# A change to a kernel

A Trainium2 kernel in raw Bass. Each change is traced through the code before it is run; then its result is given, and at the end why.

## The inputs

From the reference program:

~~~python
kernel_name = 'mk_seq_postln_d1_jaxref_r4_e1f632'
~~~

The reference program's inputs, by name, type and shape:

~~~text
L0_attn_X: float32 [8, 1024, 256]
L0_attn_W_Q: float32 [256, 256]
L0_attn_W_K: float32 [256, 256]
L0_attn_W_V: float32 [256, 256]
L0_ffn_w_gate: float32 [704, 256]
L0_ffn_w_up: float32 [704, 256]
L0_ffn_w_down: float32 [256, 704]
~~~

## The kernel

This version passes the check below. Parts that the changes do not touch are left out, as marked.

~~~python
from contextlib import ExitStack
import concourse.bass as bass
from concourse import mybir
F32 = mybir.dt.float32
F32R = mybir.dt.float32r
ALU = mybir.AluOpType
ACT = mybir.ActivationFunctionType
AX_X = mybir.AxisListType.X
NB = 8
L = 1024
D = 256
F = 704
P = 128
QB = 16
NT = L // P
TILES = NB * NT
DH = D // P
CW = 512
FC = 6
FP = FC * P
FH = F // 2
LAST = F - (FC - 1) * P
GAMMA = 0.9
EPS = 1e-5
DTW = 2 * L - P
MAGIC = 2.0 ** 22
SUBNORMAL = 1.5
FLOOR = SUBNORMAL * MAGIC
TIES_DOWN = 1.0 + 2.0 ** -22
MIN_SCALE = 1e-12
X_STEP = {1: 0, 5: 1}
K_STEP = {2: 0, 6: 1}
V_STEP = {3: 0, 7: 1}
Q_STEP = {4: 0, 0: 1}
LAG = 5
class Batch:
    def __init__(self, b, reg=None):
        self.b, self.reg = b, reg
    def lin(self, k, c):
        return k * self.b + c if self.reg is None else self.reg * k + (k + c)
    def odd(self, plus=0):
        return (self.b + plus) % 2 if self.reg is None else (self.reg + (1 + plus)) % 2
    def has_next(self):
        return self.reg is not None or 0 <= self.b < NB - 1
class Tile:
    def __init__(self, batch, j, lag):
        self.batch, self.off, self.lag = batch, j - lag, lag
        self.slot = (j - lag) % NT
    def n(self, k=1, c=0):
        return self.batch.lin(NT * k, k * self.off + c)
    def ok(self):
        return self.batch.reg is not None or 0 <= NT * self.batch.b + self.off < TILES
def wait(eng, sem, value):
    if not isinstance(value, int) or value > 0:
        eng.wait_ge(sem, value)
def build(nc, x, xt, wq, wk, wv, wg, wu, wd, decay, rope, ident_in, out):
# ... lines 57 to 59 left out
    with ExitStack() as ctx:
        def sb(name, shape, dt=F32):
            return ctx.enter_context(nc.sbuf_tensor(name, shape, dt))
        def ps(name, shape):
            return ctx.enter_context(nc.psum_tensor(name, shape, F32))
        def sem(name):
            return ctx.enter_context(nc.semaphore(name))
# ... lines 67 to 70 left out
        wd_h = sb("wd_h", [P, FC, D], F32R)
# ... lines 72 to 83 left out
        xqt_l = sb("xqt_l", [P, DH, P], F32R)
        ht_h = sb("ht_h", [P, FC, P], F32R)
        ht_l = sb("ht_l", [P, FC, P], F32R)
        ident = sb("ident_sb", [P, P])
        decay_t = sb("decay_t", [P, DTW])
# ... lines 89 to 98 left out
        th = sb("th", [P, 2, FH])
        h = sb("h", [P, 2, FP])
        he = sb("he", [P, F])
        r2 = sb("r2", [P, D])
        yout = sb("yout", [P, D])
# ... lines 104 to 114 left out
        nm2 = sb("nm2", [P, 1])
        xsc = sb("xsc", [P, 3, D // QB])
        hsc = sb("hsc", [P, 3, F // QB])
        mhalf = sb("mhalf", [P, 1])
        ps_s = ps("ps_s", [P, 2, CW])
        ps_t = ps("ps_t", [P, 2, 4, P])
        ps_g = ps("ps_g", [P, 2, CW])
        ps_o = ps("ps_o", [P, CW])
        ps_y = ps("ps_y", [P, CW])
        ps_xqt = ps_y[:, D:2 * D].rearrange("p (h n) -> p h n", h=DH)
        xin_in = sem("xin_in")
        xres_in = sem("xres_in")
# ... lines 127 to 129 left out
        wqkv_arrived = [sem("wk_arrived"), sem("wq_arrived"), sem("wv_arrived")]
        w_arrived = [sem("w_arrived%d" % n) for n in range(FC + 2)]
        out_stored = sem("out_stored")
        s_done = sem("s_done")
# ... lines 134 to 137 left out
        ht_done = sem("ht_done")
        y_done = sem("y_done")
        k_done = sem("k_done")
        q_done = sem("q_done")
        v_done = sem("v_done")
        wt_done = sem("wt_done")
        exp_done = sem("exp_done")
        pth_done = sem("pth_done")
        xqth_done = sem("xqth_done")
        hth_done = sem("hth_done")
        xth_done = sem("xth_done")
        tanh_done = sem("tanh_done")
        kqh_done = sem("kqh_done")
        vh_done = sem("vh_done")
        habs_done = sem("habs_done")
        xabs_done = sem("xabs_done")
        wqkvh_done = sem("wqkvh_done")
        wth_done = sem("wth_done")
        pad_zero = sem("pad_zero")
        max_done = sem("max_done")
        ptl_done = sem("ptl_done")
        rinv_done = sem("rinv_done")
        r1_done = sem("r1_done")
        st1_done = sem("st1_done")
        mv1_done = sem("mv1_done")
        ve1_done = sem("ve1_done")
        x1_done = sem("x1_done")
        xmax_done = sem("xmax_done")
        xscale_done = sem("xscale_done")
        xinv_done = sem("xinv_done")
        xshift_done = sem("xshift_done")
        xgrid_done = sem("xgrid_done")
        xqtl_done = sem("xqtl_done")
        silu_done = sem("silu_done")
        h_done = sem("h_done")
        hmax_done = sem("hmax_done")
        hscale_done = sem("hscale_done")
# ... lines 175 to 190 left out
        wqkvl_done = sem("wqkvl_done")
        wtl_done = sem("wtl_done")
        wquant_done = sem("wquant_done")
        mhalf_set = sem("mhalf_set")
        decayed = sem("decayed")
# ... lines 196 to 201 left out
        hn_done = sem("hn_done")
        hgrid_done = sem("hgrid_done")
        hq_done = sem("hq_done")
        wn_done = sem("wn_done")
        block = ctx.enter_context(nc.Block())
        def run_batches(eng, step, after_step=None):
            for j in range(NT):
                step(Batch(0), j)
                if after_step is not None:
                    after_step(j)
            with eng.Fori(0, NB - 2) as i:
                for j in range(NT):
                    step(Batch(None, i), j)
            for j in range(NT + LAG):
                step(Batch(NB - 1), j)
        def rotation(batch, j):
            if j in K_STEP and batch.has_next():
                return 1, K_STEP[j], 1, 2 * K_STEP[j]
            if j == 0:
                return 0, 1, 0, 3
            if j in Q_STEP and batch.has_next() and j > 0:
                return 0, 0, 1, 1
            return None
        def values_chunk(batch, j):
            return V_STEP.get(j) if batch.has_next() else None
        def projecting(batch, j):
            return rotation(batch, j) is not None or values_chunk(batch, j) is not None
        WR = FC + 2
        WG = FC + 3
# ... lines 231 to 238 left out
        def w_rows(n):
            return LAST if n == FC - 1 else P
        def w_values(n):
            return w_buffers[n][0:w_rows(n), 0:2 * D if n < FC else F]
        def w_magnitude(n):
            return w_magnitudes[n % 2][0:w_rows(n), 0:2 * D if n < FC else F]
        def w_scale(n):
            return w_scales[n % 3][0:w_rows(n), :, 0:(2 * D if n < FC else F) // QB]
        def w_bank(g):
            return (ps_y if g % 2 else ps_o)[:].rearrange("p (a n) -> p a n", a=4)
        @block.sync
        def _(sp):
            def load_chunk(batch, q):
                if batch.reg is None:
                    src = x_chunks[batch.lin(2, q)]
                else:
                    src = x_chunks[bass.ds(batch.lin(2, q), 1)].rearrange("o p a n -> (o p) a n")
                sp.dma_start(xin[:], src).then_inc(xin_in, 16)
            def tile_of(dram, tile):
                if tile.batch.reg is None:
                    return dram[tile.n()]
                return dram[bass.ds(tile.n(), 1)].rearrange("o p d -> (o p) d")
            def load_weights(n):
                if n < FC:
                    for g, w in enumerate((wg, wu)):
                        sp.dma_start(w_values(n)[:, g * D:(g + 1) * D], w[n * P:n * P + w_rows(n), :])\
                            .then_inc(w_arrived[n], 16)
                else:
                    a = n - FC
                    sp.dma_start(w_values(n), wd[a * P:(a + 1) * P, :]).then_inc(w_arrived[n], 16)
            sp.dma_start(ident[:], ident_in).then_inc(ident_arrived, 16)
            load_chunk(Batch(0), 0)
            sp.dma_start(rope_t[:], rope[0]).then_inc(rope_in, 16)
            load_weights(0)
            load_weights(1)
            sp.wait_ge(xtl_done, 1)
            load_chunk(Batch(0), 1)
            load_weights(2)
            load_weights(3)
            sp.wait_ge(rotmul_done, 4)
            sp.dma_start(rope_t[:], rope[1]).then_inc(rope_in, 16)
            sp.wait_ge(xtl_done, 2)
            load_weights(4)
            load_weights(5)
            sp.wait_ge(rot_done, 4)
            load_weights(6)
            load_weights(7)
            sp.wait_ge(wt_done, 2)
            sp.dma_start(decay_t[:], decay).then_inc(decay_arrived, 16)
            def step(batch, j):
                t = Tile(batch, j, 0)
                if t.ok():
                    wait(sp, r1_done, t.n())
                    sp.dma_start(xres[:], tile_of(x_tiles, t)).then_inc(xres_in, 16)
                if j in (0, 2) and batch.has_next():
                    wait(sp, xtl_done, batch.lin(2, 2 + j // 2))
                    if j == 0 and batch.reg is None:
                        sp.wait_ge(wt_done, FC)
                    load_chunk(batch, 2 + j // 2)
                if j == 1 and batch.has_next():
                    wait(sp, rotmul_done, batch.lin(8, 8))
                    sp.dma_start(rope_t[:], rope[0]).then_inc(rope_in, 16)
                if j == 5 and batch.has_next():
                    wait(sp, rotmul_done, batch.lin(8, 8 + 4))
                    sp.dma_start(rope_t[:], rope[1]).then_inc(rope_in, 16)
                t = Tile(batch, j, LAG)
                if t.ok():
                    wait(sp, y2_done, t.n(1, 1))
                    sp.dma_start(tile_of(out_tiles, t), yout[:]).then_inc(out_stored, 16)
            run_batches(sp, step)
            sp.wait_ge(out_stored, 16 * TILES)
        @block.tensor
        def _(pe):
            def product(dst, terms, last_inc, start=True, stop=True):
                n = len(terms)
                for i, (a_h, a_l, b_h, b_l) in enumerate(terms):
                    pe.matmul(dst, a_h, b_h, start=(start and i == 0), stop=False)
                    pe.matmul(dst, a_h, b_l, start=False, stop=False)
                    mm = pe.matmul(dst, a_l, b_h, start=False, stop=(stop and i == n - 1))
                if last_inc is not None:
                    mm.then_inc(last_inc, 1)
            def transposes(dst, sources, done):
                for i, src in enumerate(sources):
                    r = src.shape[0]
                    mm = pe.transpose(dst[:, i, 0:r], src, ident[0:r, 0:r])
                mm.then_inc(done, 1)
            def project(which, done):
                for m in range(2):
                    cols = slice(which * D + m * P, which * D + (m + 1) * P)
                    product(ps_g[:, m, :],
                            [(wqkv_h[:, a, cols], wqkv_l[:, a, cols], xt_h[:, a, :], xt_l[:, a, :])
                             for a in range(DH)], done if m == 1 else None)
            def values(bank):
                for n in range(4):
                    rows = slice(n * P, (n + 1) * P)
                    product(bank[:, n // 2, (n % 2) * D:(n % 2 + 1) * D],
                            [(xt_h[:, a, rows], xt_l[:, a, rows], wqkv_h[:, a, 2 * D:], wqkv_l[:, a, 2 * D:])
                             for a in range(DH)], v_done if n % 2 else None)
            def weight_transposes(g):
                if g < FC:
                    pe.wait_ge(wquant_done, g + 1)
                    sources = [w_values(g)[:, m * P:(m + 1) * P] for m in range(4)]
                else:
                    pe.wait_ge(wquant_done, WR)
                    pe.wait_ge(pad_zero, 1)
                    sources = [h[:, a, c * P:(c + 1) * P] for c in (2 * (g - FC), 2 * (g - FC) + 1) for a in range(2)]
                if g >= 2:
                    pe.wait_ge(wtl_done, g - 1)
                if g == 6:
                    pe.wait_ge(r1_done, 1)
                transposes(w_bank(g), sources, wt_done)
            pe.wait_ge(wqkvl_done, 1)
            pe.wait_ge(xtl_done, 1)
            project(1, k_done)
            pe.wait_ge(wqkvl_done, 3)
            values(ps_s)
            pe.wait_ge(rotmul_done, 2)
            project(0, q_done)
            pe.wait_ge(xtl_done, 2)
            pe.wait_ge(vl_done, 1)
            values(ps_s)
            pe.wait_ge(rotmul_done, 4)
            project(1, k_done)
# ... lines 362 to 364 left out
            def scores(batch, j, kc):
                def key(t, a, kc):
                    return t[:, bass.ds(batch.odd() * (DH * L) + (a * L + kc * CW), CW)]
                cols = slice((j % 4) * P, (j % 4 + 1) * P)
                product(ps_s[:, kc, :],
                        [(q_h[:, j // 4, a, cols], q_l[:, j // 4, a, cols], key(k_h, a, kc), key(k_l, a, kc))
                         for a in range(DH)], s_done if kc == 1 else None)
            def gate_up(r):
                for g in range(2):
                    cols = slice(r * FH, (r + 1) * FH)
                    product(ps_g[:, g, 0:FH],
                            [(xqt_h[:, a, :], xqt_l[:, a, :], wgu_h[:, a, g, cols], wgu_l[:, a, g, cols])
                             for a in range(DH)], gu_done if g == 1 else None)
            def step(batch, j):
# ... lines 379 to 392 left out
                    wait(pe, h_done, dn.n(2, 2))
                    if not dn.ok():
                        pe.wait_ge(rotmul_done, 6)
                        pe.wait_ge(vl_done, 2)
                        wait(pe, rotmul_done, 8 if j else 6)
                if rot is not None:
                    which, c, on, _ = rot
                    wait(pe, xtl_done, batch.lin(2, 2 * on + c + 1))
                    project(which, k_done if which else q_done)
                if c_v is not None:
                    wait(pe, xtl_done, batch.lin(2, 2 + c_v + 1))
                    values(ps_g)
                if now.ok():
                    scores(batch, j, 1)
                if gu.ok():
                    wait(pe, xq_done, gu.n(1, 1))
                    wait(pe, r2_done, fin.n())
                    if isinstance(gu.n(), int) and gu.n() == 0:
                        pe.wait_ge(wtl_done, WG)
                    transposes(ps_xqt, [xv[:, a * P:(a + 1) * P] for a in range(DH)], xqt_done)
                if prev.ok():
                    vb = -1 if j == 0 else 0
                    wait(pe, ptl_done, prev.n(2, 1))
                    wait(pe, vl_done, batch.lin(2, 2 * vb + 2))
                    wait(pe, r1_done, prev.n())
                    if isinstance(prev.n(), int) and prev.n() == 0:
                        pe.wait_ge(wtl_done, 5)
                    def val(t, n):
                        return t[:, bass.ds(batch.odd(vb) * (NT * D) + n * D, D)]
                    def over_keys(tiles):
                        return [(pt_h[:, n, :], pt_l[:, n, :], val(v_h, n), val(v_l, n)) for n in tiles]
                    product(ps_o[:, 0:D], over_keys(range(NT // 2)), None, stop=False)
                    wait(pe, ptl_done, prev.n(2, 2))
                    product(ps_o[:, 0:D], over_keys(range(NT // 2, NT)), o_done, start=False)
                if gu.ok():
                    wait(pe, xqtl_done, gu.n(1, 1))
                    wait(pe, h_done, gu.n(2, 0))
                    if rot is not None:
                        wait(pe, rotmul_done, batch.lin(8, 8 * rot[2] + 2 * rot[3] + 2))
                    if c_v is not None:
                        wait(pe, vl_done, batch.lin(2, 2 + c_v + 1))
                    gate_up(0)
                if fin.ok():
                    wait(pe, htl_done, fin.n(2, 2))
                    wait(pe, r2_done, fin.n())
                    if gu.ok():
                        wait(pe, xqtl_done, gu.n(1, 1))
                    product(ps_y[:, 0:D], [(ht_h[:, n, :], ht_l[:, n, :], wd_h[:, n, :], wd_l[:, n, :])
                                           for n in range(FC)], y_done)
                if dn.ok():
                    wait(pe, hq_done, dn.n(1, 1))
                    if prev.ok():
                        wait(pe, ptl_done, prev.n(2, 2))
                    transposes(ps_t[:, 0], [h[:, dn.slot % 2, n * P:(n + 1) * P] for n in range(4)], ht_done)
                    transposes(ps_t[:, 1], [h[:, dn.slot % 2, n * P:(n + 1) * P] for n in range(4, FC)], ht_done)
                if gu.ok():
                    wait(pe, h_done, gu.n(2, 1))
                    gate_up(1)
            def after_step(j):
                for g in {0: (2, 3, 4, 5), 1: range(6, WG)}.get(j, ()):
                    weight_transposes(g)
            run_batches(pe, step, after_step)
        @block.scalar
        def _(act):
            def xt_high():
                nc.scalar.copy(xt_h[:], xin[:]).then_inc(xth_done, 1)
            def v_high(odd, c, i):
                nc.scalar.copy(v_h[:, bass.ds(odd * (NT * D) + (c * 4 + 2 * i) * D, 2 * D)], ps_g[:, i, :])\
                    .then_inc(vh_done, 1)
            def rotated_high(which, odd, c, src=rot_buffers[0]):
                if which:
                    for a in range(DH):
                        ins = nc.scalar.copy(k_h[:, bass.ds(odd * (DH * L) + (a * L + c * CW), CW)],
                                             src[:, a, :])
                else:
                    ins = nc.scalar.copy(q_h[:, c], src)
                ins.then_inc(kqh_done, 1)
            def weight_magnitude(n):
                act.wait_ge(wn_done, n + 1)
                if n >= 2:
                    act.wait_ge(wgrid_done, n - 1)
                nc.scalar.activation(w_magnitude(n), w_values(n), ACT.Abs, scale=MAGIC).then_inc(wabs_done, 1)
            def weight_high(g):
                act.wait_ge(wt_done, g + 1)
                if g < FC:
                    r = w_rows(g)
                    dst = wgu_h[:, :, :, g * P:g * P + r].rearrange("p a g n -> p g a n")
                    src = w_bank(g).rearrange("p (g a) n -> p g a n", g=2)[:, :, :, 0:r]
                else:
                    m = g - FC
                    dst = wd_h[:, 2 * m:2 * m + 2, :].rearrange("p c (a n) -> p c a n", a=2)
                    src = w_bank(g).rearrange("p (c a) n -> p c a n", c=2)
                nc.scalar.copy(dst, src).then_inc(wth_done, 1)
            def first_rotated(n, which, c, src=rot_buffers[0]):
                act.wait_ge(rot_done, 2 * n)
                rotated_high(which, 0, c, src)
# ... lines 489 to 518 left out
            def probs_high(tile, g):
                wait(act, pt_done, tile.n(2, g + 1))
                nc.scalar.copy(pt_h[:, 4 * g:4 * g + 4, :], ps_t[:, g]).then_inc(pth_done, 1)
            def step(batch, j):
                now, prev, gu, dn, _, end = (Tile(batch, j, lag) for lag in range(6))
                def tanh(tile, r):
                    wait(act, gu_done, tile.n(2, r + 1))
                    wait(act, h_done, tile.n(2, r - 1))
                    if isinstance(tile.n(), int) and tile.n() == 0:
                        act.wait_ge(wgrid_done, WR)
                    nc.scalar.activation(th[:, r, :], ps_g[:, 0, 0:FH], ACT.Tanh, scale=0.5).then_inc(tanh_done, 1)
                if dn.ok():
# ... lines 531 to 534 left out
                if gu.ok():
                    wait(act, xn_done, gu.n(1, 1))
                    wait(act, xgrid_done, gu.n())
                    nc.scalar.activation(xe[:], xv[:], ACT.Abs, scale=MAGIC).then_inc(xabs_done, 1)
                if prev.ok():
                    probs_high(prev, 1)
                turned = rotation(batch, j - 1)
                urgent = j == NT - 1
                def high_of_turned():
                    which, c, on, n = turned
                    wait(act, rot_done, batch.lin(8, 8 * on + 2 * n + 2))
                    wait(act, s_done, batch.lin(NT, 4 if which == 0 and on else 0))
                    rotated_high(which, batch.odd(on), c)
                if turned is not None and urgent:
                    high_of_turned()
                def h_magnitude():
                    if dn.ok():
                        wait(act, hn_done, dn.n(1, 1))
                        wait(act, hgrid_done, dn.n())
                        if isinstance(dn.n(), int) and dn.n() == 0:
                            act.wait_ge(wgrid_done, WR)
                        nc.scalar.activation(he[:], h[:, dn.slot % 2, 0:F], ACT.Abs).then_inc(habs_done, 1)
                c = values_chunk(batch, j)
                if c is not None:
                    wait(act, o_done, batch.lin(NT, 0))
                    for i in range(2):
                        wait(act, v_done, batch.lin(4, 4 + 2 * c + i + 1))
                        v_high(batch.odd(1), c, i)
                def x1_high():
                    if gu.ok():
                        wait(act, xqt_done, gu.n(1, 1))
                        wait(act, gu_done, gu.n(2, 0))
                        nc.scalar.copy(xqt_h[:], ps_xqt).then_inc(xqth_done, 1)
                if projecting(batch, j):
                    h_magnitude()
                    x1_high()
                else:
                    x1_high()
                def exponential():
                    if now.ok():
                        wait(act, max_done, now.n(1, 1))
                        wait(act, pt_done, now.n(2, 0))
                        wait(act, rinv_done, now.n(1, -1))
                        if j == 0 and batch.b == 0 and batch.reg is None:
                            act.wait_ge(wqkvl_done, 2)
                        nc.scalar.activation(prob[:], ps_s[:].rearrange("p a n -> p (a n)"), ACT.Exp,
                                             bias=nmax[:, now.slot % 2:now.slot % 2 + 1], scale=1.0,
                                             accum_out=esum[:, now.slot % 2:now.slot % 2 + 1])\
                            .then_inc(exp_done, 1)
                if j in X_STEP and batch.has_next():
# ... lines 585 to 601 left out
                if dn.ok():
                    wait(act, y_done, dn.n())
                    wait(act, ht_done, dn.n(2, 1))
                    nc.scalar.copy(ht_h[:, 0:4, :], ps_t[:, 0]).then_inc(hth_done, 1)
                    wait(act, ht_done, dn.n(2, 2))
                    nc.scalar.copy(ht_h[:, 4:FC, :], ps_t[:, 1, 0:2]).then_inc(hth_done, 1)
            def after_step(j):
                if j == 0:
                    weight_high(2)
                    weight_high(3)
                    weight_magnitude(6)
                    weight_magnitude(7)
                    weight_high(4)
                    weight_high(5)
                elif j == 1:
                    for g in range(6, WG):
                        weight_high(g)
            run_batches(act, step, after_step)
        @block.vector
        def _(dve):
            tt = nc.vector.tensor_tensor
            stt = nc.vector.scalar_tensor_tensor
            def blocks(t):
                return t.rearrange("p (n k) -> p n k", k=QB)
            def v_low(batch, c, i):
                wait(dve, vh_done, batch.lin(4, 4 + 2 * c + i + 1))
                at = bass.ds(batch.odd(1) * (NT * D) + (c * 4 + 2 * i) * D, 2 * D)
                ins = tt(v_l[:, at], ps_g[:, i, :], v_h[:, at].bitcast(F32), ALU.subtract)
                if i == 1:
                    ins.then_inc(vl_done, 1)
            def rot_mul(w, i, dst=rot_buffers):
                tab = rope_t[:, 2 * w + i, :].unsqueeze(1).to_broadcast([P, 2, CW])
                tt(dst[i], ps_g[:], tab, ALU.mult).then_inc(rotmul_done, 1)
            def block_max(src, sc, done):
                nc.vector.tensor_reduce(sc[:, 2, :], blocks(src), AX_X, ALU.max,
                                        apply_absolute_value=True).then_inc(done, 1)
            def block_scales(sc, done, sign=1):
                nc.vector.tensor_scalar(sc[:, 1, :], sc[:, 2, :], TIES_DOWN / 6.0, MIN_SCALE, ALU.mult, ALU.max)
                nc.vector.tensor_scalar(sc[:, 0, :], sc[:, 2, :], sign / 6.0, sign * MIN_SCALE, ALU.mult,
                                        ALU.max if sign > 0 else ALU.min)\
                    .then_inc(done, 1)
            def reciprocals(sc, done):
                nc.vector.reciprocal(sc[:, 1, :], sc[:, 1, :]).then_inc(done, 1)
            def probs_low(tile, g):
                wait(dve, pth_done, tile.n(2, g + 1))
                tt(pt_l[:, 4 * g:4 * g + 4, :], ps_t[:, g], pt_h[:, 4 * g:4 * g + 4, :].bitcast(F32),
                   ALU.subtract).then_inc(ptl_done, 1)
            def h_low(tile, g):
                lo, n = ((0, 4), (4, 2))[g]
                wait(dve, hth_done, tile.n(2, g + 1))
                tt(ht_l[:, lo:lo + n, :], ps_t[:, g, 0:n], ht_h[:, lo:lo + n, :].bitcast(F32),
                   ALU.subtract).then_inc(htl_done, 1)
            def magic(e, done):
                nc.vector.tensor_scalar(e, e, SUBNORMAL, MAGIC, ALU.max, ALU.mult).then_inc(done, 1)
            def weight_units(rounds):
                for n in rounds:
                    dve.wait_ge(w_arrived[n], 32 if n < FC else 16)
                    if n >= 3:
                        dve.wait_ge(wquant_done, n - 2)
                    block_max(w_values(n), w_scale(n), hmax_done)
                for n in rounds:
                    dve.wait_ge(hmax_done, n + 1)
                    block_scales(w_scale(n), hscale_done, -1)
                for n in rounds:
                    dve.wait_ge(hscale_done, n + 1)
                    reciprocals(w_scale(n), hinv_done)
                for n in rounds:
                    if n >= 2:
                        continue
                    v, sc = w_values(n), w_scale(n)
                    dve.wait_ge(hinv_done, n + 1)
                    tt(blocks(v), blocks(v), sc[:, 1, :].unsqueeze(2).to_broadcast([v.shape[0], sc.shape[2], QB]),
                       ALU.mult).then_inc(wn_done, 1)
            def weight_grid(rounds):
                for n in rounds:
                    dve.wait_ge(wabs_done, n + 1)
                    stt(out=w_values(n), in0=w_magnitude(n), scalar=FLOOR, in1=w_values(n), op0=ALU.max,
                        op1=ALU.add).then_inc(wshift_done, 1)
                for n in rounds:
                    dve.wait_ge(wshift_done, n + 1)
                    stt(out=w_values(n), in0=w_magnitude(n), scalar=FLOOR, in1=w_values(n), op0=ALU.max,
                        op1=ALU.subtract).then_inc(wgrid_done, 1)
            def weight_low(g):
                dve.wait_ge(wth_done, g + 1)
                if g < FC:
                    r = w_rows(g)
                    dst = wgu_l[:, :, :, g * P:g * P + r].rearrange("p a g n -> p g a n")
                    hi = wgu_h[:, :, :, g * P:g * P + r].rearrange("p a g n -> p g a n")
                    src = w_bank(g).rearrange("p (g a) n -> p g a n", g=2)[:, :, :, 0:r]
                else:
                    m = g - FC
                    dst = wd_l[:, 2 * m:2 * m + 2, :].rearrange("p c (a n) -> p c a n", a=2)
                    hi = wd_h[:, 2 * m:2 * m + 2, :].rearrange("p c (a n) -> p c a n", a=2)
                    src = w_bank(g).rearrange("p (c a) n -> p c a n", c=2)
                tt(dst, src, hi.bitcast(F32), ALU.subtract).then_inc(wtl_done, 1)
            def first_rotation(n, which, dst=rot_buffers):
                dve.wait_ge(rope_in, 16 * (1 if n < 3 else 2))
                dve.wait_ge(k_done if which else q_done, 2 if n == 3 else 1)
                if n == 3:
                    dve.wait_ge(kql_done, 1)
                rot_mul(which, 0, dst)
                rot_mul(which, 1, dst)
            def first_values_low(c):
                dve.wait_ge(vh_done, 2 * c + 2)
                at = slice(c * 4 * D, (c + 1) * 4 * D)
                tt(v_l[:, at], ps_s[:].rearrange("p a n -> p (a n)"), v_h[:, at].bitcast(F32), ALU.subtract)\
                    .then_inc(vl_done, 1)
            nc.vector.memset(h[:, :, F:FP], 0.0).then_inc(pad_zero, 1)
            def weight_low_qkv(n):
                src, at = ((prob[:, 0:2 * D], slice(D, 2 * D)), (prob[:, 2 * D:4 * D], slice(0, D)),
                           (th_flat[:, 0:2 * D], slice(2 * D, 3 * D)))[n]
                dve.wait_ge(wqkvh_done, n + 1)
                tt(wqkv_l[:, :, at], src.rearrange("p (a n) -> p a n", a=DH), wqkv_h[:, :, at].bitcast(F32),
                   ALU.subtract).then_inc(wqkvl_done, 1)
            weight_low_qkv(0)
            dve.wait_ge(xth_done, 1)
            tt(xt_l[:], xin[:], xt_h[:].bitcast(F32), ALU.subtract).then_inc(xtl_done, 1)
            weight_low_qkv(1)
            weight_units((0, 1))
            weight_low_qkv(2)
            first_rotation(1, 1)
            first_values_low(0)
            first_rotation(2, 0, rot_borrowed)
            dve.wait_ge(xth_done, 2)
            tt(xt_l[:], xin[:], xt_h[:].bitcast(F32), ALU.subtract).then_inc(xtl_done, 1)
            weight_grid((0, 1))
            weight_units((2, 3))
            first_values_low(1)
            first_rotation(3, 1)
            dve.wait_ge(rotmul_done, 6)
            tt(rot_a[:, 0, :], rot_a[:, 0, :], rot_b[:, 1, :], ALU.subtract).then_inc(rot_done, 1)
            tt(rot_a[:, 1, :], rot_a[:, 1, :], rot_b[:, 0, :], ALU.add).then_inc(rot_done, 1)
            weight_grid((2, 3))
            dve.wait_ge(kqh_done, 3)
            for a in range(DH):
                at = slice(a * L + CW, a * L + 2 * CW)
                ins = tt(k_l[:, at], rot_a[:, a, :], k_h[:, at].bitcast(F32), ALU.subtract)
            ins.then_inc(kql_done, 1)
            weight_low(0)
# ... lines 741 to 743 left out
            def step(batch, j):
                now, prev, gu, dn, fin, end = (Tile(batch, j, lag) for lag in range(6))
                rot, c_v = rotation(batch, j), values_chunk(batch, j)
                def silu(tile, r):
                    wait(dve, tanh_done, tile.n(2, r + 1))
                    stt(out=th[:, r, :], in0=th[:, r, :], scalar=1.0, in1=ps_g[:, 0, 0:FH],
                        op0=ALU.add, op1=ALU.mult).then_inc(silu_done, 1)
                    wait(dve, silu_done, tile.n(2, r + 1))
                    wait(dve, ht_done, tile.n(2, -2))
                    if isinstance(tile.n(), int) and tile.n() < 2:
                        dve.wait_ge(wt_done, WG)
                    stt(out=h[:, tile.slot % 2, r * FH:(r + 1) * FH], in0=th[:, r, :], scalar=0.5,
                        in1=ps_g[:, 1, 0:FH], op0=ALU.mult, op1=ALU.mult).then_inc(h_done, 1)
                if dn.ok():
                    silu(dn, 1)
                hv = h[:, dn.slot % 2, 0:F]
                def h_max():
                    if dn.ok():
                        wait(dve, h_done, dn.n(2, 2))
                        wait(dve, hq_done, dn.n())
                        block_max(hv, hsc, hmax_done)
                def h_scales():
                    if dn.ok():
                        wait(dve, hmax_done, dn.n(1, WR + 1))
                        block_scales(hsc, hscale_done)
                def h_reciprocals():
                    if dn.ok():
                        wait(dve, hscale_done, dn.n(1, WR + 1))
                        reciprocals(hsc, hinv_done)
                def x_shift():
                    if gu.ok():
                        wait(dve, xabs_done, gu.n(1, 1))
                        stt(out=xv[:], in0=xe[:], scalar=FLOOR, in1=xv[:], op0=ALU.max, op1=ALU.add)\
                            .then_inc(xshift_done, 1)
                def x_grid():
                    if gu.ok():
                        wait(dve, xshift_done, gu.n(1, 1))
                        stt(out=xv[:], in0=xe[:], scalar=FLOOR, in1=xv[:], op0=ALU.max, op1=ALU.subtract)\
                            .then_inc(xgrid_done, 1)
                def xqt_low():
                    if gu.ok():
                        wait(dve, xqth_done, gu.n(1, 1))
                        tt(xqt_l[:], ps_xqt, xqt_h[:].bitcast(F32), ALU.subtract).then_inc(xqtl_done, 1)
                def row_max():
                    if prev.ok():
                        wait(dve, exp_done, prev.n(1, 1))
                        nc.vector.reciprocal(rinv[:], esum[:, prev.slot % 2:prev.slot % 2 + 1])\
                            .then_inc(rinv_done, 1)
                    if now.ok():
                        wait(dve, s_done, now.n(1, 1))
                        wait(dve, exp_done, now.n(1, -1))
                        nc.vector.tensor_reduce(nmax[:, now.slot % 2:now.slot % 2 + 1],
                                                ps_s[:].rearrange("p a n -> p (a n)"), AX_X, ALU.max,
                                                negate=True).then_inc(max_done, 1)
                def h_magic():
                    if dn.ok():
                        wait(dve, habs_done, dn.n(1, 1))
                        magic(he[:], hmagic_done)
                def h_shift():
                    if dn.ok():
                        wait(dve, hmagic_done, dn.n(1, 1))
                        tt(hv, hv, he[:], ALU.add).then_inc(hshift_done, 1)
                if projecting(batch, j):
                    h_max()
# ... lines 808 to 829 left out
                    h_shift()
                    row_max()
                else:
                    x_shift()
                    h_max()
                    x_grid()
                    h_scales()
                    if prev.ok():
                        probs_low(prev, 0)
                    h_reciprocals()
                    if prev.ok():
                        probs_low(prev, 1)
                    xqt_low()
                    row_max()
                    h_magic()
                    h_shift()
                    if dn.ok():
                        wait(dve, hshift_done, dn.n(1, 1))
                        tt(hv, hv, he[:], ALU.subtract).then_inc(hgrid_done, 1)
                if prev.ok():
                    wait(dve, rinv_done, prev.n(1, 1))
                    wait(dve, xres_in, prev.n(16, 16))
                    wait(dve, o_done, prev.n(1, 1))
                    stt(out=r1[:], in0=ps_o[:, 0:D], scalar=rinv[:, 0:1], in1=xres[:],
                        op0=ALU.mult, op1=ALU.add).then_inc(r1_done, 1)
                    wait(dve, r1_done, prev.n(1, 1))
                    nc.vector.bn_stats(st1[:], r1[:]).then_inc(st1_done, 1)
                    wait(dve, st1_done, prev.n(1, 1))
                if end.ok():
                    wait(dve, rs2_done, end.n(1, 1))
                    stt(out=nm2[:], in0=mv2[:, 0:1], scalar=-1.0, in1=rs2[:], op0=ALU.mult, op1=ALU.mult)\
                        .then_inc(nm2_done, 1)
                if prev.ok():
                    nc.vector.bn_aggr(mv1[:], st1[:]).then_inc(mv1_done, 1)
                    wait(dve, mv1_done, prev.n(1, 1))
                    wait(dve, rs1_done, prev.n())
                    nc.vector.tensor_scalar(ve1[:], mv1[:, 1:2], EPS, None, ALU.add).then_inc(ve1_done, 1)
                if gu.ok():
                    silu(gu, 0)
                if prev.ok():
                    wait(dve, rs1_done, prev.n(1, 1))
                    nc.vector.tensor_scalar(x1[:, prev.slot % 4, :], r1[:], mv1[:, 0:1], rs1[:, 0:1],
                                            ALU.subtract, ALU.mult).then_inc(x1_done, 1)
                if fin.ok():
                    wait(dve, y_done, fin.n(1, 1))
                    wait(dve, y2_done, fin.n())
                    tt(r2[:], ps_y[:, 0:D], x1[:, fin.slot % 4, :], ALU.add).then_inc(r2_done, 1)
                if prev.ok():
                    wait(dve, x1_done, prev.n(1, 1))
                    wait(dve, xq_done, prev.n())
                    block_max(x1[:, prev.slot % 4, :], xsc, xmax_done)
                if dn.ok():
                    h_low(dn, 0)
                if dn.ok():
                    h_low(dn, 1)
                if fin.ok():
                    wait(dve, r2_done, fin.n(1, 1))
                    nc.vector.bn_stats(st2[:], r2[:]).then_inc(st2_done, 1)
                if fin.ok():
                    wait(dve, st2_done, fin.n(1, 1))
# ... lines 890 to 892 left out
                if fin.ok():
                    nc.vector.bn_aggr(mv2[:], st2[:]).then_inc(mv2_done, 1)
                if prev.ok():
                    wait(dve, xscale_done, prev.n(1, 1))
                    reciprocals(xsc, xinv_done)
                if fin.ok():
                    wait(dve, mv2_done, fin.n(1, 1))
                    wait(dve, rs2_done, fin.n())
                    nc.vector.tensor_scalar(ve2[:], mv2[:, 1:2], EPS, None, ALU.add).then_inc(ve2_done, 1)
            def after_step(j):
                if j == 0:
                    weight_low(2)
                    weight_low(3)
                    weight_units((6, 7))
                    weight_low(4)
                    weight_low(5)
                    weight_grid((6, 7))
                elif j == 1:
                    for g in range(6, WG):
                        weight_low(g)
            run_batches(dve, step, after_step)
        @block.gpsimd
        def _(pool):
            tt = nc.gpsimd.tensor_tensor
            def blocks(t):
                return t.rearrange("p (n k) -> p n k", k=QB)
            def rotate_even(n, bufs=rot_buffers):
                wait(pool, rotmul_done, n)
                tt(bufs[0][:, 0, :], bufs[0][:, 0, :], bufs[1][:, 1, :], ALU.subtract).then_inc(rot_done, 1)
            def rotate_odd(bufs=rot_buffers):
                tt(bufs[0][:, 1, :], bufs[0][:, 1, :], bufs[1][:, 0, :], ALU.add).then_inc(rot_done, 1)
            def rotated_low(which, odd, c, src=rot_buffers[0]):
                if which:
                    for a in range(DH):
                        at = bass.ds(odd * (DH * L) + (a * L + c * CW), CW)
                        ins = tt(k_l[:, at], src[:, a, :], k_h[:, at].bitcast(F32), ALU.subtract)
                else:
                    ins = tt(q_l[:, c], src, q_h[:, c].bitcast(F32), ALU.subtract)
                ins.then_inc(kql_done, 1)
            nc.gpsimd.memset(mhalf[:], -0.5).then_inc(mhalf_set, 1)
            def times_scale(dst, src, sc, which):
                n = src.shape[1] // QB
                return tt(blocks(dst), blocks(src), sc[:, which, :].unsqueeze(2).to_broadcast([P, n, QB]), ALU.mult)
            def weight_units(n):
                v, sc = w_values(n), w_scale(n)
                pool.wait_ge(hinv_done, n + 1)
                tt(blocks(v), blocks(v), sc[:, 1, :].unsqueeze(2).to_broadcast([v.shape[0], sc.shape[2], QB]),
                   ALU.mult).then_inc(wn_done, 1)
            def weight_values(n):
                pool.wait_ge(wgrid_done, n + 1)
                v, sc = w_values(n), w_scale(n)
                tt(blocks(v), blocks(v), sc[:, 0, :].unsqueeze(2).to_broadcast([v.shape[0], sc.shape[2], QB]),
                   ALU.mult).then_inc(wquant_done, 1)
            rotate_even(2)
            rotate_odd()
            pool.wait_ge(kqh_done, 1)
            rotated_low(1, 0, 0)
            rotate_even(4, rot_borrowed)
            rotate_odd(rot_borrowed)
            weight_values(0)
            pool.wait_ge(kqh_done, 2)
            rotated_low(0, 0, 0, rot_borrowed[0])
            weight_values(1)
# ... lines 956 to 962 left out
            weight_values(5)
            pool.wait_ge(mhalf_set, 1)
            pool.wait_ge(decay_arrived, 16)
            def step(batch, j):
                now, prev, gu, dn, fin = (Tile(batch, j, lag) for lag in range(5))
                rot = rotation(batch, j)
                turned = rotation(batch, j - 1)
                urgent = j == NT - 1
                hv = h[:, dn.slot % 2, 0:F]
                def h_units():
                    if dn.ok():
                        wait(pool, hinv_done, dn.n(1, WR + 1))
                        times_scale(hv, hv, hsc, 1).then_inc(hn_done, 1)
                def x_quantised():
                    if gu.ok():
                        wait(pool, xgrid_done, gu.n(1, 1))
                        times_scale(xv[:], xv[:], xsc, 0).then_inc(xq_done, 1)
                def low_of_turned():
                    which, c, on, n = turned
                    wait(pool, kqh_done, batch.lin(4, 4 * on + n + 1))
                    rotated_low(which, batch.odd(on), c)
                if projecting(batch, j):
                    if turned is not None and urgent:
                        rotate_odd()
                    h_units()
                    x_quantised()
                    if turned is not None:
                        if urgent:
                            low_of_turned()
                        else:
                            rotate_odd()
                else:
                    x_quantised()
                    h_units()
                    if turned is not None:
                        rotate_odd()
                if j in X_STEP and batch.has_next():
                    wait(pool, xth_done, batch.lin(2, 2 + X_STEP[j] + 1))
                    tt(xt_l[:], xin[:], xt_h[:].bitcast(F32), ALU.subtract).then_inc(xtl_done, 1)
                if dn.ok() and projecting(batch, j):
                    wait(pool, hshift_done, dn.n(1, 1))
                    tt(hv, hv, he[:], ALU.subtract).then_inc(hgrid_done, 1)
                if dn.ok():
                    wait(pool, hgrid_done, dn.n(1, 1))
                    times_scale(hv, hv, hsc, 0).then_inc(hq_done, 1)
                if prev.ok():
                    wait(pool, ve1_done, prev.n(1, 1))
                    wait(pool, x1_done, prev.n())
                    tt(rs1[:], ve1[:], mhalf[:], ALU.pow).then_inc(rs1_done, 1)
                if now.ok():
                    wait(pool, exp_done, now.n(1, 1))
                    lo = L - P - P * j
                    tt(prob[:], prob[:], decay_t[:, lo:lo + L], ALU.mult).then_inc(decayed, 1)
                if prev.ok():
                    wait(pool, xinv_done, prev.n(1, 1))
                    wait(pool, xqt_done, prev.n())
                    times_scale(xv[:], x1[:, prev.slot % 4, :], xsc, 1).then_inc(xn_done, 1)
                if fin.ok():
                    wait(pool, ve2_done, fin.n(1, 1))
                    wait(pool, y2_done, fin.n())
                    tt(rs2[:], ve2[:], mhalf[:], ALU.pow).then_inc(rs2_done, 1)
                if turned is not None and not urgent:
                    low_of_turned()
                if rot is not None:
                    rotate_even(batch.lin(8, 8 * rot[2] + 2 * rot[3] + 2))
            def after_step(j):
                if j == 0:
                    weight_units(6)
                    weight_units(7)
                    weight_values(6)
                    weight_values(7)
            run_batches(pool, step, after_step)
def tables():
    import numpy as np
    f = np.float32
    c = np.arange(DTW)[None, :]
    p = np.arange(P)[:, None]
    decay = np.power(f(GAMMA), np.abs(p - c + (L - P)).astype(f)).astype(f)
    half = D // 2
    scale_vec = ((np.arange(0, D, 2, dtype=f) + f(0.4 * D)) / f(1.4 * D)).astype(f)
    power = (np.arange(L, dtype=f) / f(512.0)).astype(f)
    scale = np.power(scale_vec[None, :], power[:, None]).astype(f)
    inv_freq = (f(1.0) / np.power(f(10000.0), np.arange(half, dtype=f) / f(half))).astype(f)
    angle = (np.arange(L, dtype=f)[:, None] * inv_freq[None, :]).astype(f)
    sin, cos = np.sin(angle).astype(f), np.cos(angle).astype(f)
    down = (f(1.0) / scale).astype(f)
    rope = np.stack([cos * scale, sin * scale, cos * down, sin * down], 0).astype(f)
    rope = rope.reshape(4, 2, CW, half).transpose(1, 3, 0, 2)
    return decay, np.ascontiguousarray(rope), np.eye(P, dtype=f)
def kernel(L0_attn_X, L0_attn_W_Q, L0_attn_W_K, L0_attn_W_V, L0_ffn_w_gate, L0_ffn_w_up, L0_ffn_w_down):
# ... lines 1053 to 1055 left out
    def even_then_odd(w):
        w = np.asarray(w)
        return np.ascontiguousarray(np.concatenate([w[:, 0::2], w[:, 1::2]], axis=1))
# ... lines 1059 to 1071 left out
    }
    nc = bacc.Bacc("TRN2", target_bir_lowering=False, num_devices=1)
    args = [nc.dram_tensor(n, a.shape, mybir.dt.from_np(a.dtype), kind="ExternalInput").ap()
            for n, a in arrays.items()]
    out = nc.dram_tensor("out", arrays["x"].shape, F32, kind="ExternalOutput").ap()
# ... lines 1077 to 1080 left out
~~~

## The check

Each version is built for the chip and then run in the instruction-level simulator with its race detector on. The run must end, and the outputs must be finite and agree with the reference within bounds. A version can fail by a data race, a semaphore race, a deadlock, NaN or inf, wrong values, a read of memory that it has not written, or a refusal by the build. The simulator fills memory that was never written with NaN and refuses most reads of bytes that still belong to an earlier tile.

## Change 1, to the kernel above

~~~diff
--- before.py
+++ after.py
@@ -153,7 +153,6 @@
         xabs_done = sem("xabs_done")
         wqkvh_done = sem("wqkvh_done")
         wth_done = sem("wth_done")
-        pad_zero = sem("pad_zero")
         max_done = sem("max_done")
         ptl_done = sem("ptl_done")
         rinv_done = sem("rinv_done")
@@ -339,8 +338,7 @@
                     pe.wait_ge(wquant_done, g + 1)
                     sources = [w_values(g)[:, m * P:(m + 1) * P] for m in range(4)]
                 else:
-                    pe.wait_ge(wquant_done, WR)
-                    pe.wait_ge(pad_zero, 1)
+                    pe.wait_ge(wquant_done, WR + 1)
                     sources = [h[:, a, c * P:(c + 1) * P] for c in (2 * (g - FC), 2 * (g - FC) + 1) for a in range(2)]
                 if g >= 2:
                     pe.wait_ge(wtl_done, g - 1)
@@ -408,7 +406,7 @@
                     wait(pe, xq_done, gu.n(1, 1))
                     wait(pe, r2_done, fin.n())
                     if isinstance(gu.n(), int) and gu.n() == 0:
-                        pe.wait_ge(wtl_done, WG)
+                        pe.wait_ge(wtl_done, WG + 1)
                     transposes(ps_xqt, [xv[:, a * P:(a + 1) * P] for a in range(DH)], xqt_done)
                 if prev.ok():
                     vb = -1 if j == 0 else 0
@@ -438,7 +436,10 @@
                     if gu.ok():
                         wait(pe, xqtl_done, gu.n(1, 1))
                     product(ps_y[:, 0:D], [(ht_h[:, n, :], ht_l[:, n, :], wd_h[:, n, :], wd_l[:, n, :])
-                                           for n in range(FC)], y_done)
+                                           for n in range(FC - 1)], None, stop=False)
+                    pe.matmul(ps_y[:, 0:D], ht_h[:, FC - 1, :], wd_h[:, FC - 1, :], start=False, stop=False)
+                    pe.matmul(ps_y[:, 0:D], ht_l[0:LAST, FC - 1, :], wd_h[0:LAST, FC - 1, :], start=False, stop=True)\
+                        .then_inc(y_done, 1)
                 if dn.ok():
                     wait(pe, hq_done, dn.n(1, 1))
                     if prev.ok():
@@ -706,7 +707,6 @@
                 at = slice(c * 4 * D, (c + 1) * 4 * D)
                 tt(v_l[:, at], ps_s[:].rearrange("p a n -> p (a n)"), v_h[:, at].bitcast(F32), ALU.subtract)\
                     .then_inc(vl_done, 1)
-            nc.vector.memset(h[:, :, F:FP], 0.0).then_inc(pad_zero, 1)
             def weight_low_qkv(n):
                 src, at = ((prob[:, 0:2 * D], slice(D, 2 * D)), (prob[:, 2 * D:4 * D], slice(0, D)),
                            (th_flat[:, 0:2 * D], slice(2 * D, 3 * D)))[n]
@@ -845,7 +845,7 @@
                     h_shift()
                     if dn.ok():
                         wait(dve, hshift_done, dn.n(1, 1))
-                        tt(hv, hv, he[:], ALU.subtract).then_inc(hgrid_done, 1)
+                        tt(he[:], hv, he[:], ALU.subtract).then_inc(hgrid_done, 1)
                 if prev.ok():
                     wait(dve, rinv_done, prev.n(1, 1))
                     wait(dve, xres_in, prev.n(16, 16))
@@ -910,6 +910,9 @@
                 elif j == 1:
                     for g in range(6, WG):
                         weight_low(g)
+                    under = wd_h[LAST:, FC - 1, :]
+                    tt(under.rearrange("p (a n) -> p a n", a=2), w_bank(WG - 1)[LAST:, 2:4, :],
+                       under.bitcast(F32).rearrange("p (a n) -> p a n", a=2), ALU.subtract).then_inc(wtl_done, 1)
             run_batches(dve, step, after_step)
         @block.gpsimd
         def _(pool):
@@ -1001,10 +1004,12 @@
                     tt(xt_l[:], xin[:], xt_h[:].bitcast(F32), ALU.subtract).then_inc(xtl_done, 1)
                 if dn.ok() and projecting(batch, j):
                     wait(pool, hshift_done, dn.n(1, 1))
-                    tt(hv, hv, he[:], ALU.subtract).then_inc(hgrid_done, 1)
+                    tt(he[:], hv, he[:], ALU.subtract).then_inc(hgrid_done, 1)
                 if dn.ok():
                     wait(pool, hgrid_done, dn.n(1, 1))
-                    times_scale(hv, hv, hsc, 0).then_inc(hq_done, 1)
+                    times_scale(hv, he[:], hsc, 0)
+                    times_scale(h[:, dn.slot % 2, F:FP], he[:, F - LAST:F], hsc[:, :, (F - LAST) // QB:], 0)\
+                        .then_inc(hq_done, 1)
                 if prev.ok():
                     wait(pool, ve1_done, prev.n(1, 1))
                     wait(pool, x1_done, prev.n())
@@ -1031,6 +1036,8 @@
                     weight_units(7)
                     weight_values(6)
                     weight_values(7)
+                    pool.wait_ge(wquant_done, WR)
+                    pool.tensor_copy(h[:, :, F:FP], h[:, :, F - LAST:F]).then_inc(wquant_done, 1)
             run_batches(pool, step, after_step)
 def tables():
     import numpy as np
~~~

### Trace

1. The hunks in order.
- `pad_zero` goes, both the semaphore and its memset of `h[:, :, F:FP]`.
- `weight_transposes(g >= FC)` now waits `wquant_done >= WR + 1` (9).
- The first `ps_xqt` transposes wait `wtl_done >= WG + 1` (10).
- The `ps_y` product runs `product` over chunks 0..4, then a K=128 matmul and a K=64 matmul for chunk 5.
- DVE's last subtraction of the h grid writes `he`, not `hv`.
- DVE `after_step(1)` adds a subtraction into `wd_h[64:, 5, :]` from `w_bank(8)`, incrementing `wtl_done`.
- Pool's projecting subtraction also writes `he`. Two scalings follow, into `hv` and into `h[:, slot, 704:768]`.
- Pool `after_step(0)` waits `wquant_done >= 8` and copies `h[:, :, 640:704]` to `h[:, :, 704:768]`, incrementing `wquant_done`.

2. Sizes. LAST = 704 - 640 = 64, FP - F = 64 and F - LAST = 640. The copy is [128, 2, 64] to [128, 2, 64] without overlap. For the second scaling, `n = src.shape[1] // QB` is 64/16 = 4, and `hsc[:, :, 40:]` leaves 44 - 40 = 4 scales. Destination and source are both 64 wide. Shapes agree.

3. Who writes the pad before its first read? Formerly it was the memset. Now Pool runs `weight_values(6)` and `weight_values(7)`, which bring `wquant_done` to 8, and waits for 8. That wait also orders the copy after the scalings. The copy then raises it to 9. The definition of `w_buffers` is left out, but the transposes of g >= 6 take their weights from `h[:, a, ...]`, so rounds 6 and 7 live there. PE's wait for 9 can be met only after the copy, since only Pool increments this semaphore, eight times and then once. DVE's waits on `n - 2` and PE's on `g + 1` for g < 6 reach at most 6, so the extra increment does not reach them. Closed.

4. What lies in chunk 5 of the weights? For g = 8, c is 4 and 5, and the bank holds (c4,a0), (c4,a1), (c5,a0), (c5,a1). Slots 2:4 are therefore c5. Rows 0..63 are columns 640..703 and rows 64..127 are the copy of the same. `weight_high(8)` puts the high part on all rows. The new line makes rows 64..127 equal bank minus high, which is the low part. `under` has shape [64, 256], viewed as [64, 2, 128]; the bank slice is [64, 2, 128]. Match.

5. Is the sum still right? Chunk 5 of `ht_h` has h_hi on rows 0..63 and the duplicate on 64..127. The K=128 matmul gives h_hi*w_hi + h_hi*w_lo. The K=64 matmul gives h_lo*w_hi on rows 0..63. These are the three terms of `product`. Chunk 0 has start=True and the rest start=False, so the two added matmuls accumulate, on the same partitions and columns. Per the Trainium skill's PSUM page, a matmul without the first flag adds where the bits are set; the chunks before set them. `y_done` still rises once per tile, on the last matmul, and matmuls complete in program order.

6. Is the duplicate present for each tile? Pool writes the pad from `he[:, 640:704]` with scales 40..43, as `hv` columns 640..703 get. The values are identical. The `hq_done` increment is on the second scaling only. Both cover all 128 partitions, and each Q7 core takes its own partitions in order, so the later completion covers the earlier write. PE's transposes wait `hq_done >= n+1`.

7. May the pad write hit a transpose still reading it? Tile n uses slot n % 2. The previous reader is tile n-2. `silu` for n waits `ht_done >= 2n - 2`, which is both increments of tiles 0..n-2, and the chain h_done, hmax, hinv, hn, hgrid leads to Pool. For tiles 0 and 1, the wait `wt_done >= WG` covers the weight transposes that read the pad. For n = 5 the wait is 8, so tiles 0..3 are done, tile 3 included. Closed.

8. `he` now lives longer: Pool reads it after `hgrid_done`. ACT's Abs write of the next tile waits `hgrid_done >= n`, which no longer covers this read. Does anything? It also waits `hn_done >= n + 1`. That increment comes from Pool's `h_units` of tile n, queued in the next step behind both scalings of tile n-1. Each core has passed those before finishing `h_units`, so the read has ended. DVE's `magic` waits `habs_done`, later still. Tile 0 waits `wgrid_done >= WR`. The gap is closed by `wait(act, hn_done, dn.n(1, 1))`.

9. In-place forms: `tt(he[:], hv, he[:], ...)` has output equal to in1 with the same pattern, as the old form had with in0. `hgrid_done` is waited before the scalings, on both the DVE and the Pool branch. The new write of `hv` follows the subtraction's read of it by that same wait. The middle hidden part of DVE's projecting branch is left out; the visible count of one `hgrid_done` per tile is Pool's there.

10. The DVE addition. Its neighbour before it, `weight_low(8)`, reads `wd_h[:, 4:6, :]`, and the new instruction writes `wd_h[64:, 5, :]` with no wait. Is that a hazard? It is a write after a read on one engine. The Trainium skill warns of same-engine read after write; here the later write trails the earlier instruction's reads on a strict FIFO queue. The new instruction reads nothing that `weight_low(8)` wrote (`wd_l`). Its source `wd_h` came from ACT, covered by `wth_done >= 9`. It has one PSUM and one SBUF input, both from partition 64, so neither the two-PSUM-input rule nor the two-SBUF-quadrant hang applies. The output stays F32R, as `wd_l`'s did.

11. The PSUM bank. `w_bank(8)` is `ps_o`. ACT has finished with it at `wth_done` 9. PE's next visible `ps_o` write is step 2's product for tile 1, which in program order follows the tile 0 transposes guarded by `wtl_done >= 10`. The guard runs at j = 2, where gu.n() = 0. The hidden PE lines before it cannot be checked; the visible projection, value and score code uses `ps_g` and `ps_s`. The first use of `wd_h` by the product comes at step 4, so the wait for 10 covers it too.

12. Deadlock? `wtl_done` gets 9 + 1 = 10. DVE's tenth needs `wth_done` 9, which needs `wt_done` 9 from PE's `after_step(1)`. That needs `wquant_done` 9 from Pool's `after_step(0)` and `r1_done` 1 from DVE step 1. None waits on PE step 2. The smaller waits (g - 1, and 5) still count the same instructions. No cycle.

13. Operand rules: Pool's copy and scalings are SBUF only. The K=64 matmul has both operands at partitions 0:64, and its output is all 128 partitions of one bank. `pool.tensor_copy` uses the engine handle, as `pe.matmul` does. No legality fault appears.

14. Weighing: no fault was found. The riskiest access is Pool's later read of `he` against ACT's next Abs, closed by the `hn_done` wait. Next is DVE's in-place write of `wd_h` behind its own reader, closed by queue order, then by `wtl_done >= 10` for PE. The forecast is a pass, with a small remainder for the hidden lines and the detector's view of that DVE pair.

Verdict before the run: it passes the check (chance of passing: 88 in 100).

### Result

The version failed with a data race.

~~~text
RaceCondition: Single-core race (core 0)
WRITE(wd_h) without proper synchronization with prior op READ(wd_h) which is DVE instruction #92, but this WRITE is only synchronized with DVE instructions through #90.
Prior Instruction I-4853 : DVE TensorTensor wait:S[wth_done]>=9 out=[dt.float32r@wd_l_set+1024:[[1536, 128], [1, 512]]] in=[dt.float32@ps_o_set:[[512, 128], [1, 512]], dt.float32@wd_h_set+1024:[[1536, 128], [1, 512]]] op=AluOpType.subtract  update:S[wtl_done]++1
Current Instruction I-4854 : DVE TensorTensor out=[dt.float32r@wd_h_set+99584:[[1536, 64], [1, 256]]] in=[dt.float32@ps_o_set+33024:[[512, 64], [1, 256]], dt.float32@wd_h_set+99584:[[1536, 64], [1, 256]]] op=AluOpType.subtract  update:S[wtl_done]++1
~~~

## Trying a fix

The message names two neighbouring DVE instructions. I-4853 is `weight_low(8)`: it waits `wth_done` >= 9 and reads `wd_h` from its fourth chunk on, all 128 rows. I-4854, the change's subtraction into `under`, writes `wd_h[LAST:, FC - 1, :]`, 64 rows by 256 columns inside that read, and carries no wait. DVE is known to be synchronized only through #90, while the read is #92. Step 10 saw this pair but took queue order for sufficient; the check demands completion of the read before the write. A repair has to make DVE wait for `weight_low(8)`. Its increment is the ninth of `wtl_done`, since `weight_low(g)` brings the count to g + 1 and WG is 9. Waiting there keeps the change and needs no new semaphore.

~~~diff
--- before.py
+++ after.py
@@ -911,4 +911,5 @@
                     for g in range(6, WG):
                         weight_low(g)
+                    dve.wait_ge(wtl_done, WG)
                     under = wd_h[LAST:, FC - 1, :]
                     tt(under.rearrange("p (a n) -> p a n", a=2), w_bank(WG - 1)[LAST:, 2:4, :],
~~~

The wait is met by the completion of `weight_low(8)`, so the read of `wd_h` has ended before the write. It cannot deadlock: all nine increments come from earlier DVE instructions, and the tenth comes after the wait. PE's wait for 10 is unchanged. Pool's new accesses to `he` and the pad are ordered by `hshift_done`, `hgrid_done`, `hn_done` and `hq_done`, and for the pad also by `wquant_done`, `wt_done` and `ht_done`. A second fault in the left-out lines, which this early race hid, is the remaining risk; a pass is likely. Chance of passing: 88 in 100.

The patched version passed the check.

The simulated check confirms that the wait closes the reported race and that no second fault showed; the patched version was not run on a chip. The patch keeps all that the change set out to do. The cause's "from its fourth chunk on" is the fifth chunk, index 4. The forecast's "all nine increments" counts `weight_low(1)`, which likely stands in left-out lines.

## Why change 1 failed

The rule that decides the case comes from the message: for this check, a DVE write after a DVE read of the same bytes needs a wait or an explicit drain that covers the reader's completion, and queue order alone does not count. The wait for `wth_done` >= 9 orders ACT's copy and what that copy had waited for, but not the completion of `weight_low(8)` itself. Before the change these lines needed nothing more, because no printed DVE instruction wrote `wd_h`: `weight_low` read it and wrote `wd_l`.

On a chip the harm is unlikely. By the Trainium skill's VectorE page, a Vector instruction whose input starts in another quadrant than the last read from that memory is held until every earlier one has finished. `weight_low(8)` starts at partition 0 and the new subtraction at 64, so it is held. The page calls this a model, and no chip run is shown.

The trace in hindsight. Step 10 went wrong. It asked the right question about the right pair and closed it with "the later write trails the earlier instruction's reads on a strict FIFO queue". That takes issue order for completion order. The Trainium skill's strict FIFO statement concerns the queue, and its warning about read after write gives no licence for write after read. The printed code showed that `weight_low` increments `wtl_done` and that the new lines wait for nothing.

The step also looked at quadrants only for the two-input hang. The rule that could have supported an order on the chip, the held instruction at a change of start quadrant, was not used, and it would not have bound the checker.

Step 14 then named "the detector's view of that DVE pair" as a remainder, yet closed the pair by queue order. Step 12's count of 10 for `wtl_done` is right, but counts for PE do not order DVE's own pair. Step 8's closing of `he` by `hn_done` needed no mending: the patched version passed with that wait unchanged.

To carry over. When a change adds a write on DVE behind a DVE instruction that reads the same bytes, look for a wait or an explicit drain that can pass only once that reader has completed. Queue order does not satisfy this race detector, even where the chip's start-quadrant rule would hold the write.
